# A change to a kernel

A Trainium2 kernel in raw Bass for eight cores. Each change is traced through the code before it is run; then its result is given, and at the end why.

## The inputs

From the reference program:

~~~python
kernel_name = 'mk_adj_preln_d4_adj_r2_cc2d4e'
~~~

The reference program's inputs, by name, type and shape, before any split over the cores:

~~~text
x: float32 [8, 1024, 128]
adj: float32 [8, 1024, 1024]
L0_gnn_eps: float32 [1]
L0_gnn_W1: float32 [128, 256]
L0_gnn_b1: float32 [256]
L0_gnn_W2: float32 [256, 128]
L0_gnn_b2: float32 [128]
L1_gnn_W: float32 [128, 128]
L1_gnn_b: float32 [128]
L2_gnn_W_q: float32 [128, 128]
L2_gnn_W_k: float32 [128, 128]
L2_gnn_W_v: float32 [128, 128]
L2_gnn_W_e: float32 [8, 1]
L2_gnn_W_o: float32 [128, 128]
L3_gnn_W: float32 [4, 128, 128]
L3_gnn_w1: float32 [4, 128]
L3_gnn_b1: float32 [4]
L3_gnn_w2: float32 [4, 128]
L3_gnn_b2: float32 [4]
L3_gnn_alpha: float32 [4]
L3_gnn_bias: float32 [4, 128]
~~~

## The kernel

This version passes the check below. Parts that the changes do not touch are left out, as marked.

~~~python
from contextlib import ExitStack
import numpy as np
import concourse.bass as bass
from concourse import mybir
F32 = mybir.dt.float32
BF16 = mybir.dt.bfloat16
I32 = mybir.dt.int32
ALU = mybir.AluOpType
ACT = mybir.ActivationFunctionType
AX = mybir.AxisListType
P = 128
MASKED = -1.0e30
PENALTY = 1.0e9
LN_EPS = 1e-5
TINY = 1e-20
LEAK = 0.2
def graph_layers(nc, x_in, adj_rows, adj_cols, early_in, late_in, w3_rows_in, out, scratch, shifts, rho_row, sizes):
    _, T, D = x_in.shape
    N = T * P
    C1, H, H3 = sizes["hidden"] // P, sizes["heads"], sizes["gat_heads"]
    HD = D // H
    HALF = 512
    NH = N // HALF
    PARTS = 3
    KS = 6 * HD
    RING = 8
    SCALE = float(HD) ** -0.5
    HT = T // 2
    LN_ACT = T - 2
    WARM = (10, 14, 20, 14, 4, 18, 3)
    assert D == P and NH == 2 and H == 8 and T == 8 and H3 == 4
    uses, count = {}, [0] * 4
    def use(unit, *key):
        uses[key] = (unit, count[unit])
        count[unit] += 1
    use(0, "agg", 0)
    use(1, "hid", 0)
    use(0, "hid", 1)
    use(1, "mlp", 0)
    use(0, "mlp", 1)
    use(2, "amax")
    use(1, "agg", 1)
    use(0, "lin1", 0)
    use(1, "lin1", 1)
    use(2, "hT", 2)
    use(3, "q")
    use(0, "k")
    use(1, "v")
    DIRECT = 2
    MAX_ORDER = [0, 2, 3, 4, 1, 5, 6, 7]
    for h in range(H):
        for i, t in enumerate(MAX_ORDER):
            use((h * T + i + 2) % 4, "max", h, t)
        if h == 5:
            use(2, "maxT", 0)
    use(3, "maxT", 1)
    FOLDS = 6
    fold_order = []
    for h in range(H):
        fold_order += [(h - 1, 1), (h - 1, 2), (h, 0), (h - 1, 3), (h - 1, 4), (h - 1, 5)] if h else [(h, 0)]
    fold_order += [(H - 1, step) for step in range(1, FOLDS)]
    use(2, "pv", 0)
    use(3, "pv", 1)
    BLOCKS = [(j, g) for j in range(T) for g in range(2)]
    HG = H // 2
    for j, g in BLOCKS:
        for h in range(HG * g, HG * g + HG):
            use(h % 2, "score", j, h)
    for k in range(NH):
        use(k, "oN", k)
    for k in range(NH):
        use(2 + k, "oT", k)
    for k in range(NH):
        use(k, "wo", k)
    use(2, "hT", 3)
    use(3, "f12")
    use(2, "f2t")
    use(2, "f2b")
    use(2, "ca")
    for t in range(T):
        use((t + 1) % 2, "fts", t)
    use(3, "rho")
    for c in range(T // 2):
        use(3, "base", c)
    for h in range(H3):
        use(h % 2, "acc", h)
    VW = P + 1
    ACC_W = VW + 1
    ACC_PARTS = [(0, 1, 2), (3, 4, 5), (6, 7)]
    with ExitStack() as ctx:
        def sb(name, shape, dt=F32):
            return ctx.enter_context(nc.sbuf_tensor(name, shape, dt))
        def sem(name):
            return ctx.enter_context(nc.semaphore(name))
        U = [ctx.enter_context(nc.psum_tensor(f"U{i}", [P, N], F32)) for i in range(4)]
        fields = {}
        def pack(tensor, widths):
            at = 0
            for name, width in widths.items():
                fields[name] = tensor[:, at:at + width]
                at += width
            assert at == tensor.shape[1]
# ... lines 103 to 124 left out
        mask0 = sb("mask0", [P, N], BF16)
        kh = [adjB[:, h, N:2 * N] for h in range(H)]
        maskN = [mask0[:, :]] + [adjB[:, t - 1, 0:N] for t in range(1, T)]
        val, expo, elu_total = adjN[:, 4, :], adjN[:, 5, :], adjN[:, 6, :]
# ... lines 129 to 133 left out
        stacks = sb("stacks", [P, 2 * H * N], BF16)
        qs = stacks[:, 0:H * N].rearrange("p (h n) -> p h n", h=H)
        ks = stacks[:, H * N:].rearrange("p (h n) -> p h n", h=H)
        s32 = stacks[:, :].bitcast(F32)
        V_END = T * H3 * VW
# ... lines 139 to 146 left out
        misc = sb("misc", [P, 3 * N])
        parts = misc[:, :].bitcast(BF16).rearrange("p (s k n) -> p s k n", s=2, k=PARTS)
        va = sb("va", [P, T, H, 32])
        xin = sb("xin", [P, T, P])
# ... lines 151 to 158 left out
        RD = len(rd)
# ... lines 160 to 178 left out
        setup_pool = sem("setup_pool")
        setup_dve = sem("setup_dve")
        u12_ready = sem("u12_ready")
        w3a_ready = sem("w3a_ready")
        rows_in = [sem(f"rows_in{i}") for i in range(T)]
        cols_in = [sem(f"cols_in{i}") for i in range(T)]
        adj_max = sem("adj_max")
        adj_sum = sem("adj_sum")
        plain_sum = sem("plain_sum")
        mask_ready = sem("mask_ready")
        x_based = sem("x_based")
        x_stored = sem("x_stored")
        out_ready = sem("out_ready")
        full = [sem(f"full{i}") for i in range(4)]
        free = [sem(f"free{i}") for i in range(4)]
        own_dve = sem("own_dve")
        passed = sem("passed")
        mneg_ready = sem("mneg_ready")
        ln_var = sem("ln_var")
        ln_rstd = sem("ln_rstd")
        ln_coef = sem("ln_coef")
        h_ready = sem("h_ready")
        h_rest = sem("h_rest")
        deg_ok = sem("deg_ok")
        deg_power = sem("deg_power")
        parts_own = sem("parts_own")
        parts_ready = sem("parts_ready")
        parts_out = sem("parts_out")
        k_head = sem("k_head")
        stacked = sem("stacked")
        folded = sem("folded")
        shift_out = sem("shift_out")
        shift_in = [sem(f"shift_in{c}") for c in range(2)]
        half_out = sem("half_out")
        ones_row = sem("ones_row")
        m0_ready = sem("m0_ready")
        pm_ready = sem("pm_ready")
        pm_used = sem("pm_used")
        weights = sem("weights")
        pv_half = sem("pv_half")
        tile_used = sem("tile_used")
        f2_part = sem("f2_part")
        rho_small = sem("rho_small")
        rho_clipped = sem("rho_clipped")
        rho_out = sem("rho_out")
        rho_in = [sem(f"rho_in{h}") for h in range(H3)]
        decays = sem("decays")
        d_ready = sem("d_ready")
        k_ready = sem("k_ready")
        hb_ready = sem("hb_ready")
        rd_ready = sem("rd_ready")
        mixed = sem("mixed")
        ones_col = sem("ones_col")
        acc_part = sem("acc_part")
        val_ready = sem("val_ready")
        exp_ready = sem("exp_ready")
        elu_done = sem("elu_done")
        block = ctx.enter_context(nc.Block())
        def wait_full(eng, *key):
            u, n = uses[key]
            eng.wait_ge(full[u], n + 1)
            return U[u]
        def wait_free(*key):
            u, n = uses[key]
            nc.tensor.wait_ge(free[u], n + 1)
            return U[u]
        def wait_read(eng, *key):
            u, n = uses[key]
            eng.wait_ge(free[u], n + 2)
        def wait_fold(eng, h, step):
            eng.wait_ge(folded, fold_order.index((h, step)) + 1)
        def apart(eng):
            eng.sem_inc(passed, 1)
        def wait_normalised(eng, i, t):
            if t < LN_ACT:
                eng.wait_ge(h_ready, i * LN_ACT + t + 1)
            else:
                eng.wait_ge(h_rest, i + 1)
        def freed(ins, *key):
            return ins.then_inc(free[uses[key][0]], 1)
        def filled(ins, *key):
            return ins.then_inc(full[uses[key][0]], 1)
        E0 = T * H
        W0 = T * H + T
        def sums_of(h, part):
            u, at = (U[h % 2], (part[0] // 3) * HALF) if part[0] < 6 else (U[2], (h % 2) * HALF)
            return u[:, at:at + len(part) * ACC_W].rearrange("p (t c) -> p t c", c=ACC_W)[:, :, P]
        def acc_of(h, t):
            if t < 6:
                at = (t // 3) * HALF + (t % 3) * ACC_W
                return U[h % 2][:, at:at + VW]
            at = (h % 2) * HALF + (t - 6) * ACC_W
            return U[2][:, at:at + VW]
        @block.sync
        def _(sp):
            for k in range(2):
                c = slice(k * HT, (k + 1) * HT)
                sp.dma_start(xin[:, c, :], x_in[:, c, :]).then_inc(x_loaded[k], 16)
            sp.dma_start(early[:, :], early_in).then_inc(early_loaded, 16)
            for t in range(T):
                sp.dma_start(adjT[:, t, :], adj_cols[t]).then_inc(cols_in[t], 16)
            for t in range(T):
                sp.dma_start(adjN[:, t, :], adj_rows[t]).then_inc(rows_in[t], 16)
            sp.dma_start(late[:, :], late_in).then_inc(late_loaded, 16)
            sp.dma_start(ring[:, 2, :], w3_rows_in).then_inc(w3v_loaded, 16)
            for s in range(2):
                sp.wait_ge(parts_ready, s + 1)
                sp.dma_start(scratch[s].rearrange("k r n -> r k n"), parts[:, s, :, :]).then_inc(parts_out, 16)
            sp.wait_ge(parts_out, 32)
            for s, dst in ((0, qs), (1, ks)):
                src = scratch[s].rearrange("k (h d) n -> k d h n", h=H)
                order = (0, 0, 0, 1, 1, 2) if s == 0 else (0, 1, 2, 0, 1, 0)
                for i, k in enumerate(order):
                    sp.dma_start(dst[i * HD:(i + 1) * HD, :, :], src[k]).then_inc(stacked, 16)
            for c in range(2):
                wait_read(sp, "maxT", c)
                sp.dma_start(shifts[c * 4 * N:(c + 1) * 4 * N].rearrange("(k p) -> k p", p=P), mrow[:, c, :]).then_inc(shift_out, 16)
                sp.wait_ge(shift_out, 16 * c + 16)
                sp.dma_start(qs[KS:KS + 1, 4 * c:4 * c + 4, :].rearrange("a h n -> a (h n)"),
                             shifts[c * 4 * N:(c + 1) * 4 * N].unsqueeze(0)).then_inc(shift_in[c], 16)
            wait_read(sp, "rho")
            sp.dma_start(rho_row.rearrange("(k p) -> k p", p=P), rho_rows).then_inc(rho_out, 16)
            sp.wait_ge(rho_out, 16)
            for h in range(H3):
                sp.dma_start(rho[h], rho_row[h * N:(h + 1) * N].unsqueeze(0).to_broadcast([P, N])).then_inc(rho_in[h], 16)
            for k, part in enumerate(ACC_PARTS):
                c = slice(part[0], part[-1] + 1)
                sp.wait_ge(out_ready, k + 1)
                sp.dma_start(out[:, c, :], elu_total.rearrange("p (t d) -> p t d", t=T)[:, c, :]).then_inc(x_stored, 16)
            sp.wait_ge(x_stored, len(ACC_PARTS) * 16)
        @block.gpsimd
        def _(pool):
            nc.gpsimd.memset(ident[:, :], 0.0).then_inc(setup_pool, 1)
            nc.gpsimd.memset(one, 1.0).then_inc(setup_pool, 1)
            nc.gpsimd.memset(mhalf, -0.5).then_inc(setup_pool, 1)
            nc.gpsimd.memset(minus_one, -1.0).then_inc(setup_pool, 1)
            pool.wait_ge(setup_pool, 4)
            nc.gpsimd.affine_select(out=ident[:, :], in_=ident[:, :], compare_op=ALU.not_equal, fill=1.0,
                                    base=0, pattern=[[-1, P]], channel_multiplier=1).then_inc(setup_pool, 1)
            pool.wait_ge(setup_pool, 5)
            def norm(k, between=None):
                for half in range(2):
                    c = slice(half * HT, half * HT + HT)
                    pool.wait_ge(ln_var, 2 * k + half + 1)
                    nc.gpsimd.tensor_tensor(rstd[:, c], ve[:, c], mhalf[:, c], ALU.pow).then_inc(ln_rstd, 1)
                    if half == 0 and between:
                        between()
            def degree_power(k):
                c = slice(k * HT, (k + 1) * HT)
                pool.wait_ge(deg_ok, k + 1)
                nc.gpsimd.tensor_tensor(dpos[:, c], degc[:, c], mhalf[:, c], ALU.pow).then_inc(deg_power, 1)
            norm(0)
            pool.wait_ge(ln_rstd, 2)
            nc.gpsimd.memset(ks[KS:KS + 1, :, :], 1.0).then_inc(ones_row, 1)
            pool.wait_ge(ones_row, 1)
            wait_normalised(pool, 0, LN_ACT - 1)
# ... lines 335 to 338 left out
            norm(2)
            for s, (name, src) in enumerate((("q", tmpT), ("k", m0))):
                wait_read(pool, name)
                nc.gpsimd.tensor_tensor(src[:, :], src[:, :], parts[:, s, 0, :], ALU.subtract).then_inc(parts_own, 1)
                pool.wait_ge(parts_own, 2 * s + 1)
                apart(pool)
                nc.gpsimd.tensor_copy(parts[:, s, 1, :], src[:, :]).then_inc(parts_own, 1)
                pool.wait_ge(parts_own, 2 * s + 2)
                nc.gpsimd.tensor_tensor(parts[:, s, 2, :], src[:, :], parts[:, s, 1, :], ALU.subtract).then_inc(parts_ready, 1)
            for j in range(T):
                if j:
                    pool.wait_ge(pm_ready, j)
                else:
                    pool.wait_ge(parts_ready, 2)
                apart(pool)
# ... lines 354 to 373 left out
        def _(act):
            def normalise(k, src):
                for t in range(LN_ACT):
                    if t % HT == 0:
                        act.wait_ge(ln_coef, 2 * k + t // HT + 1)
                    nc.scalar.activation(hN[:, t, :], src[:, t, :], ACT.Relu, bias=nm[:, t:t + 1],
                                         scale=rstd[:, t:t + 1]).then_inc(h_ready, 1)
            def to_sbuf(dst, *key):
                u = wait_full(act, *key)
                freed(nc.scalar.activation(dst, u[:, :], ACT.Copy), *key)
            def to_sbuf_halves(dst, *key):
                u = wait_full(act, *key)
                nc.scalar.activation(dst[:, 0:HALF], u[:, 0:HALF], ACT.Copy).then_inc(half_out, 1)
                freed(nc.scalar.activation(dst[:, HALF:N], u[:, HALF:N], ACT.Copy), *key)
            def row_sum(t):
                act.wait_ge(rows_in[t], 16)
                nc.scalar.activation(dump, adjN[:, t, :], ACT.Copy, accum_out=asum[:, t:t + 1]).then_inc(plain_sum, 1)
                act.wait_ge(plain_sum, t + 1)
            def exp_sum(t):
                act.wait_ge(adj_max, t + 1)
                nc.scalar.activation(dump, adjN[:, t, :], ACT.Exp, bias=namax[:, t:t + 1],
                                     accum_out=esum[:, t:t + 1]).then_inc(adj_sum, 1)
                act.wait_ge(adj_sum, t + 1)
            def shift_row(c):
                u = wait_full(act, "maxT", c)
                freed(nc.scalar.activation(mrow[:, c, :], u[0:4 * T, 0:P], ACT.Copy), "maxT", c)
            normalise(0, xin)
            for t in range(3):
                row_sum(t)
            to_sbuf_halves(tmpT, "agg", 0)
            row_sum(3)
            act.wait_ge(early_loaded, 16)
            for c in range(C1):
                u = wait_full(act, "hid", c)
                freed(nc.scalar.activation(hid[:, c, :], u[:, :], ACT.Relu, bias=b1c[:, c:c + 1]), "hid", c)
            for t in range(HT, T):
                row_sum(t)
            to_sbuf(amT[:, :], "amax")
            normalise(1, x)
            for t in range(T):
                exp_sum(t)
            to_sbuf_halves(tmpT, "agg", 1)
            nc.scalar.activation(va[:, :, :, HD:32], one.unsqueeze(1).unsqueeze(1).to_broadcast([P, T, H, 32 - HD]), ACT.Copy)
            normalise(2, x)
            to_sbuf_halves(hT, "hT", 2)
            u = wait_full(act, "q")
            nc.scalar.activation(parts[:, 0, 0, :], u[:, :], ACT.Copy, scale=SCALE)
            freed(nc.scalar.activation(tmpT[:, :], u[:, :], ACT.Copy, scale=SCALE), "q")
            u = wait_full(act, "v")
            freed(nc.scalar.activation(va[:, :, :, 0:HD], u[:, :].rearrange("p (t h d) -> p t h d", t=T, h=H), ACT.Copy), "v")
            for h in range(H):
                if h >= 2:
                    wait_fold(act, h - 2, FOLDS - 1)
                for t in MAX_ORDER:
                    if t >= DIRECT:
                        to_sbuf(folds[:, h % 2, t - DIRECT, :], "max", h, t)
                if h == 5:
                    shift_row(0)
            shift_row(1)
            for b, (j, g) in enumerate(BLOCKS):
                for h4 in range(HG):
                    n = b * HG + h4
                    wait_read(act, "score", j, HG * g + h4)
                    nc.scalar.activation(ring[:, n % RING, :], ring[:, n % RING, :], ACT.Exp).then_inc(weights, 1)
            for k in range(NH):
                u = wait_full(act, "pv", 1)
                c = slice(k * HALF, (k + 1) * HALF)
                ins = nc.scalar.activation(hT[:, c], u[:, c], ACT.Copy)
                if k == 0:
                    ins.then_inc(pv_half, 1)
                else:
                    freed(ins, "pv", 1)
            def exp_adj(j):
                act.wait_ge(d_ready, j + 1)
                act.wait_ge(tile_used, E0 + j - RING + 1)
                nc.scalar.activation(ring[:, j, :], adjT[:, j, :], ACT.Exp).then_inc(weights, 1)
            def penalty(j):
                act.wait_ge(weights, E0 + j + 1)
                nc.scalar.activation(adjT[:, j, :], adjT[:, j, :], ACT.Exp, scale=PENALTY).then_inc(k_ready, 1)
            exp_adj(0)
            for k in range(NH):
                u = wait_full(act, "oT", k)
                freed(nc.scalar.activation(hT[:, k * HALF:(k + 1) * HALF], u[:, 0:HALF], ACT.Copy), "oT", k)
            for j in range(1, 4):
                exp_adj(j)
            normalise(3, x)
            to_sbuf_halves(hT, "hT", 3)
            for j in range(4, T):
                exp_adj(j)
            nc.scalar.activation(vals[:, :, :, P], one.unsqueeze(1).to_broadcast([P, T, H3]), ACT.Copy).then_inc(ones_col, 1)
            wait_read(act, "f2b")
            nc.scalar.activation(td[:, :, :], f2m[:, :, :], ACT.Exp)
            nc.scalar.activation(dj[:, :, :], f2m[:, :, :], ACT.Exp, scale=LEAK).then_inc(decays, 1)
            nc.scalar.activation(rhoN[:, :, :].rearrange("p h t -> p t h"), f1x[:, :, :], ACT.Exp, scale=-(1.0 - LEAK)).then_inc(rho_small, 1)
            penalty(0)
            u = wait_full(act, "rho")
            freed(nc.scalar.activation(rho_rows, u[0:H3 * T, 0:P], ACT.Copy), "rho")
            for j in range(1, T):
                penalty(j)
            def scaled_rho(h, j):
                n = h * T + j
                if n >= RD:
                    act.wait_ge(mixed, n - RD + 1)
                else:
                    act.wait_ge(decays, 1)
                if j == 0:
                    act.wait_ge(rho_in[h], 16)
                nc.scalar.activation(rd[n % RD], rho[h], ACT.Copy, scale=dj[:, j, h:h + 1]).then_inc(rd_ready, 1)
            def elu_exp(h):
                act.wait_ge(val_ready, h + 1)
                if h:
                    act.wait_ge(elu_done, h)
                nc.scalar.activation(expo, val, ACT.Exp, bias=minus_one).then_inc(exp_ready, 1)
            for h in range(H3):
                for j in range(T):
# ... lines 489 to 491 left out
                    if h == 0 and j == 3:
                        act.wait_ge(tile_used, W0)
                        freed(nc.scalar.activation(caT[:, :], U[2][:, :], ACT.Copy), "ca")
            h = H3 - 1
            elu_exp(h - 1)
            act.wait_ge(elu_done, h)
            for k, part in enumerate(ACC_PARTS):
                c = slice(part[0] * P, (part[-1] + 1) * P)
                act.wait_ge(val_ready, h + 1 + k)
                nc.scalar.activation(expo[:, c], val[:, c], ACT.Exp, bias=minus_one).then_inc(exp_ready, 1)
        @block.tensor
        def _(pe):
            for i in range(4):
                pe.sem_inc(free[i], 1)
            pe.wait_ge(setup_pool, 5)
            def half(ap, i):
                return ap[:, i * HALF:(i + 1) * HALF]
            def halves(u, lhsT, rhs, second=None):
                for i in range(NH):
                    if i and second:
                        second()
                    last = pe.matmul(half(u, i), lhsT, half(rhs, i), start=True, stop=True)
                return last
            def made(*key):
                wait_read(pe, *key)
            def half_made(i):
                pe.wait_ge(half_out, i + 1)
            def aggregate(i, diag):
                u = wait_free("agg", i)
                for m in range(T):
                    if i == 0:
                        pe.wait_ge(cols_in[m], 16)
                    wait_normalised(pe, i, m)
                    for k in range(NH):
                        pe.matmul(half(u, k), hN[:, m, :], half(adjT[:, m, :], k), start=(m == 0), stop=False, skip_group_check=True)
                    last = pe.matmul(u[:, m * P:(m + 1) * P], hN[:, m, :], diag, start=False, stop=(m == T - 1), skip_group_check=True)
                filled(last, "agg", i)
            def features_up(k, *key):
                u = wait_free(*key)
                for t in range(T):
                    if t == HT:
                        keep_clock(WARM[4])
                    wait_normalised(pe, k, t)
                    last = pe.transpose(u[:, t * P:(t + 1) * P], hN[:, t, :], ident[:, :])
                filled(last, *key)
            def keep_clock(count):
                for _ in range(count):
                    pe.matmul(U[3][:, 0:P], ident[:, :], ident[:, :], start=True, stop=True)
            keep_clock(WARM[0])
            pe.wait_ge(setup_dve, 1)
# ... lines 542 to 544 left out
            for c in range(C1):
                u = wait_free("hid", c)
                filled(halves(u, w1[:, c * P:(c + 1) * P], tmpT, None if c else lambda: made("agg", 0)), "hid", c)
            for k in range(2):
                for c in range(C1):
# ... lines 550 to 552 left out
                    for t in range(HT):
                        n = k * HT + t
                        last = pe.matmul(u[:, t * P:(t + 1) * P], hid[:, c, n * P:(n + 1) * P], w2[:, c, :],
                                         start=(c == 0 and t == 0), stop=(c == C1 - 1), skip_group_check=True)
                filled(last, "mlp", k)
            u = wait_free("amax")
# ... lines 559 to 563 left out
            aggregate(1, ident[:, :])
            pe.wait_ge(late_loaded, 16)
            half_made(1)
            for k in range(2):
                u = wait_free("lin1", k)
                if k:
                    made("agg", 1)
                for t in range(HT):
                    n = k * HT + t
                    last = pe.matmul(u[:, t * P:(t + 1) * P], tmpT[:, n * P:(n + 1) * P], wT[:, 0, :], start=True, stop=True)
                filled(last, "lin1", k)
            keep_clock(WARM[2])
            features_up(2, "hT", 2)
            half_made(2)
            u = wait_free("k")
            filled(halves(u, wT[:, 2, :], hT, lambda: made("hT", 2)), "k")
            u = wait_free("q")
            filled(halves(u, wT[:, 1, :], hT), "q")
            u = wait_free("v")
            for t in range(T):
                last = pe.matmul(u[:, t * P:(t + 1) * P], hT[:, t * P:(t + 1) * P], wT[:, 3, :], start=True, stop=True)
            filled(last, "v")
            def turn_shifts(c):
                u = wait_free("maxT", c)
                pe.wait_ge(mneg_ready, c + 1)
                apart(pe)
                filled(pe.transpose(u[0:4 * T, 0:P], mneg[:, 4 * c:4 * c + 4, :].rearrange("p h t -> p (h t)"), ident[:, :]), "maxT", c)
            made("q")
            for h in range(H):
                pe.wait_ge(k_head, h + 1)
                for t in MAX_ORDER:
                    u = wait_free("max", h, t)
                    for i in range(NH):
                        last = pe.matmul(half(u, i), parts[:, 0, 0, t * P:(t + 1) * P], half(kh[h], i), start=True, stop=t < DIRECT)
                    if t >= DIRECT:
                        if h == 0:
                            pe.wait_ge(mask_ready, t + 1)
                        for i in range(NH):
                            last = pe.matmul(half(u, i), identB[:, :], half(maskN[t], i), start=False, stop=True)
                    filled(last, "max", h, t)
                if h == 5:
                    turn_shifts(0)
            def attend(b, k):
                j, g = BLOCKS[b]
                pv = U[uses["pv", g][0]]
                if k == 0:
                    pe.wait_ge(weights, (b + 1) * HG)
                for h4 in range(HG):
                    last = pe.matmul(pv[32 * h4:32 * h4 + 32, k * HALF:(k + 1) * HALF], va[:, j, HG * g + h4, :],
                                     half(ring[:, (b * HG + h4) % RING, :], k),
                                     start=(j == 0), stop=(j == T - 1), tile_position=(0, 32 * h4), skip_group_check=True)
                if k == 1:
                    last.then_inc(tile_used, HG)
            pe.wait_ge(stacked, 192)
            pe.wait_ge(ones_row, 1)
            made("v")
            wait_free("pv", 0)
            for b, (j, g) in enumerate(BLOCKS):
                if j == 0:
                    pe.wait_ge(shift_in[g], 16)
                for h4 in range(HG):
                    h = HG * g + h4
                    u = wait_free("score", j, h)
                    filled(halves(u, ks[0:KS + 1, h, j * P:(j + 1) * P], qs[0:KS + 1, h, :]), "score", j, h)
                    if (b, h4) == (0, 1):
                        wait_free("maxT", 1)
                        keep_clock(WARM[5])
                        turn_shifts(1)
                    if (b, h4) == (0, 2):
                        wait_free("pv", 1)
                    if (b, h4) in ((0, 2), (0, 3), (1, 0), (1, 1)):
                        keep_clock(WARM[6])
                    if b and h4 >= 2:
                        attend(b - 1, h4 - 2)
            pe.wait_ge(tile_used, T * H - HG)
            pe.sem_inc(full[uses["pv", 0][0]], 1)
            attend(len(BLOCKS) - 1, 0)
            attend(len(BLOCKS) - 1, 1)
            pe.wait_ge(tile_used, T * H)
            pe.sem_inc(full[uses["pv", 1][0]], 1)
            for k in range(NH):
                u = wait_free("oN", k)
                for g, src in ((0, tmpT), (1, hT)):
                    if k == 0 and g == 1:
                        pe.wait_ge(pv_half, 1)
                    else:
                        made("pv", g)
                    for t in range(HT):
                        n = k * HT + t
                        last = pe.transpose(u[:, g * HALF + t * P:g * HALF + (t + 1) * P], src[:, n * P:(n + 1) * P], ident[:, :])
                filled(last, "oN", k)
            for k in range(NH):
# ... lines 656 to 660 left out
            for k in range(NH):
                u = wait_free("wo", k)
                made("oT", k)
                for t in range(HT):
                    n = k * HT + t
                    last = pe.matmul(u[:, t * P:(t + 1) * P], hT[:, n * P:(n + 1) * P], wT[:, 4, :], start=True, stop=True)
                filled(last, "wo", k)
            keep_clock(WARM[3])
            features_up(3, "hT", 3)
            half_made(3)
            def softmax_adj(j):
                u = wait_free("ca") if j == 0 else U[uses[("ca",)][0]]
                pe.wait_ge(weights, E0 + j + 1)
                for k in range(NH):
                    last = pe.matmul(half(u, k), hN[:, j, :], half(ring[:, j, :], k), start=(j == 0), stop=(j == T - 1),
                                     skip_group_check=True)
                last.then_inc(tile_used, 1)
            def features(t):
                u = wait_free("fts", t)
                filled(pe.matmul(u[:, 0:H3 * P], hT[:, t * P:(t + 1) * P], fields["w3"], start=True, stop=True), "fts", t)
            u = wait_free("f12")
            pe.wait_ge(u12_ready, 1)
            for t in range(T):
                if t == HT:
                    made("hT", 3)
                last = pe.matmul(u[:, t * 2 * H3:(t + 1) * 2 * H3], hT[:, t * P:(t + 1) * P], u12[:, :, :].rearrange("p k h -> p (k h)"),
                                 start=True, stop=True)
            filled(last, "f12")
            features(0)
# ... lines 690 to 693 left out
            u = wait_free("f2b")
            filled(pe.matmul(u[:, 0:H3], f2top.to_broadcast([H3, P]), ident[0:H3, 0:H3], start=True, stop=True), "f2b")
            for t in range(2, 4):
                softmax_adj(t - 2)
# ... lines 698 to 706 left out
            def base(c):
                u = wait_free("base", c)
                made("ca")
                pe.wait_ge(w3a_ready, 1)
                for i in range(2):
                    t = 2 * c + i
                    last = pe.matmul(half(u, i), caT[:, t * P:(t + 1) * P], w3a, start=True, stop=True)
                filled(last, "base", c)
            def weigh(h, j, t):
                return pe.matmul(acc_of(h, t), ring[:, j, t * P:(t + 1) * P], vals[:, j, h, :],
                                 start=(j == 0 and t in (0, 3, 6)), stop=(j == T - 1), skip_group_check=True)
            LAST_J = 5
            pe.wait_ge(ones_col, 1)
            for h in range(H3):
                wait_free("acc", h)
                for j in range(LAST_J if h == H3 - 1 else T):
                    pe.wait_ge(mixed, h * T + j + 1)
                    for t in range(T):
                        if j == 0 and t == 6:
                            if h < 2:
                                made("ca")
                            else:
                                pe.wait_ge(val_ready, h - 1)
                        last = weigh(h, j, t)
# ... lines 731 to 740 left out
        def _(dve):
            V = nc.vector
            steps = [0]
            def own(ins):
                steps[0] += 1
                ins.then_inc(own_dve, 1)
                dve.wait_ge(own_dve, steps[0])
            def own_freed(ins, *key):
                freed(ins, *key)
                wait_read(dve, *key)
            def layer_norm(i, src, ready=None, with_degree=False):
                def coefficients(k):
                    c = slice(k * HT, k * HT + HT)
                    dve.wait_ge(ln_rstd, 2 * i + k + 1)
                    if with_degree:
                        dve.wait_ge(deg_power, k + 1)
                        own(V.tensor_tensor(dinv[:, c], deg[:, c], dpos[:, c], ALU.mult))
                        own(V.tensor_tensor(rstd[:, c], rstd[:, c], dinv[:, c], ALU.mult))
                    V.scalar_tensor_tensor(nm[:, c], mv[:, c, 0], -1.0, rstd[:, c], ALU.mult, ALU.mult).then_inc(ln_coef, 1)
                for k in range(2):
                    if ready:
                        ready(k)
                    if k:
                        coefficients(k - 1)
                    for t in range(k * HT, k * HT + HT):
                        last = V.bn_stats(st[:, t, :], src[:, t, :])
                    own(last)
                    apart(dve)
                    for t in range(k * HT, k * HT + HT):
                        last = V.bn_aggr(mv[:, t, :], st[:, t, :])
                    own(last)
                    c = slice(k * HT, k * HT + HT)
                    V.tensor_scalar(ve[:, c], mv[:, c, 1], LN_EPS, None, ALU.add).then_inc(ln_var, 1)
                coefficients(1)
                dve.wait_ge(ln_coef, 2 * i + 2)
                for t in range(LN_ACT, T):
                    ins = V.tensor_scalar(hN[:, t, :], src[:, t, :], rstd[:, t:t + 1], nm[:, t:t + 1], ALU.mult, ALU.add)
                own(ins)
                V.tensor_scalar(hN[:, LN_ACT:T, :], hN[:, LN_ACT:T, :], 0.0, None, ALU.max).then_inc(h_rest, 1)
            def half_nodes(u):
                return u[:, 0:HALF].rearrange("p (t d) -> p t d", t=HT)
            def set_diagonal(k):
                dve.wait_ge(x_loaded[k], 16)
                if k:
                    dve.wait_ge(early_loaded, 16)
                    dve.wait_ge(setup_pool, 5)
                    own(V.tensor_scalar(oneE, epsc, 1.0, None, ALU.add))
                    V.tensor_scalar(identE[:, :], ident[:, :], oneE, None, ALU.mult).then_inc(setup_dve, 1)
# ... lines 789 to 791 left out
            def degrees(k):
                c = slice(k * HT, (k + 1) * HT)
                dve.wait_ge(plain_sum, (k + 1) * HT)
                own(V.tensor_scalar(deg[:, c], asum[:, c], 1.0, None, ALU.add))
                V.tensor_scalar(degc[:, c], deg[:, c], 1e-30, None, ALU.max).then_inc(deg_ok, 1)
                own(V.tensor_scalar(deg[:, c], deg[:, c], 0.0, None, ALU.is_gt))
# ... lines 798 to 803 left out
            def add_mlp(k):
                u = wait_full(dve, "mlp", k)
                c = slice(k * HT, (k + 1) * HT)
                own_freed(V.tensor_tensor(x[:, c, :], xin[:, c, :], half_nodes(u), ALU.add), "mlp", k)
                if k:
                    degrees(1)
            dve.wait_ge(x_based, 1)
            layer_norm(1, x, ready=add_mlp, with_degree=True)
            dve.wait_ge(late_loaded, 16)
            dve.wait_ge(w3v_loaded, 16)
            own(V.tensor_scalar(wneg, wec, -1.0, None, ALU.mult))
            own(V.tensor_tensor(wabs, wec, wneg, ALU.max))
            own(V.tensor_scalar(wabs, wabs, TINY, None, ALU.max))
            own(V.tensor_scalar(wpos, wec, 0.0, None, ALU.max))
            own(V.tensor_scalar(signf[:, :], wec, 0.0, float(N), ALU.is_lt, ALU.mult))
            own(V.tensor_copy(signi[:, :], signf[:, :]))
            own(V.tensor_scalar(oma, alc, -1.0, 1.0, ALU.mult, ALU.add))
            for i in range(2):
                own(V.tensor_tensor(utmp[:, :, :], w3, w3v[:, i, :, :], ALU.mult))
                own(V.tensor_reduce(u12[:, i, :], utmp[:, :, :], AX.X, ALU.add))
            own(V.tensor_scalar(fields["b3"], fields["b3"], 1.0, None, ALU.add))
            dve.sem_inc(u12_ready, 1)
            sign = [dve.value_load(signi[0:1, h:h + 1], min_val=0, max_val=N) for h in range(H // 2)]
            for t in range(T):
                dve.wait_ge(adj_sum, max(t, 1))
                if t:
                    dve.wait_ge(mask_ready, t)
                V.tensor_scalar(maskN[t], adjN[:, t, :], 0.0, MASKED, ALU.is_equal, ALU.mult).then_inc(mask_ready, 1)
            dve.wait_ge(adj_sum, T)
            V.reciprocal(re, esum)
            def add_lin1(k):
                c = slice(k * HT, (k + 1) * HT)
                u = wait_full(dve, "lin1", k)
                for t in range(HT):
                    n = k * HT + t
                    ins = V.scalar_tensor_tensor(hN[:, n, :], u[:, t * P:(t + 1) * P], dinv[:, n:n + 1], bgr, ALU.mult, ALU.add)
                own_freed(ins, "lin1", k)
                own(V.scalar_tensor_tensor(x[:, c, :], hN[:, c, :], 0.0, x[:, c, :], ALU.max, ALU.add))
            layer_norm(2, x, ready=add_lin1)
            sign += [dve.value_load(signi[0:1, h:h + 1], min_val=0, max_val=N) for h in range(H // 2, H)]
            u = wait_full(dve, "k")
            own(V.tensor_copy(parts[:, 1, 0, :], u[:, :]))
            def head_keys(*heads):
                for h in heads:
                    V.tensor_scalar(kh[h], parts[:, 1, 0, :], headm[:, h:h + 1], None, ALU.mult).then_inc(k_head, 1)
            head_keys(0)
            freed(V.tensor_copy(m0[:, :], u[:, :]), "k")
            head_keys(1)
            def fold(h, step):
                width = HALF >> max(step - 1, 0)
                if step < 2:
                    wait_read(dve, "max", h, DIRECT + 3 * step + 2)
                    f = folds[:, h % 2, 3 * step:3 * step + 3, :]
                else:
                    wait_fold(dve, h, step - 1)
                    f = folds[:, h % 2, 0:T - DIRECT, :]
                if step == FOLDS - 1:
                    ins = V.tensor_reduce(mx[:, h, DIRECT:T], f[:, :, 0:2 * width], AX.X, ALU.max)
                else:
                    ins = V.tensor_tensor(f[:, :, 0:width], f[:, :, 0:width], f[:, :, width:2 * width], ALU.max)
                ins.then_inc(folded, 1)
            def direct_max(h, t):
                u = wait_full(dve, "max", h, t)
                apart(dve)
                freed(V.tensor_tensor_reduce(u[:, :], u[:, :], maskN[t], 1.0, 3.0 * MASKED, ALU.add, ALU.max,
                                             mx[:, h, t:t + 1]), "max", h, t)
            def shifts_of(c):
                wait_fold(dve, 4 * c + 3, FOLDS - 1)
                wait_read(dve, "max", 4 * c + 3, DIRECT - 1)
                g = slice(4 * c, 4 * c + 4)
                own(V.tensor_tensor(mneg[:, g, :], wpos[:, g].unsqueeze(2).to_broadcast([P, 4, T]),
                                    amax.unsqueeze(1).to_broadcast([P, 4, T]), ALU.mult))
                own(V.tensor_tensor(mneg[:, g, :], mneg[:, g, :], mx[:, g, :], ALU.add))
                V.tensor_scalar(mneg[:, g, :], mneg[:, g, :], -1.0, None, ALU.mult).then_inc(mneg_ready, 1)
            for h in range(H):
                direct_max(h, 0)
                if h:
                    fold(h - 1, 1)
                    fold(h - 1, 2)
                else:
                    head_keys(2, 3)
                direct_max(h, 1)
                fold(h, 0)
                if h == 0:
                    head_keys(4, 5)
                if h == 1:
                    head_keys(6, 7)
                if h:
                    fold(h - 1, 3)
                    fold(h - 1, 4)
                    fold(h - 1, 5)
                if h == 4:
                    shifts_of(0)
            for step in range(1, FOLDS):
                fold(H - 1, step)
            shifts_of(1)
            def pm_done(j):
                wait_read(dve, "score", j, H - 2)
                wait_read(dve, "score", j, H - 1)
                dve.sem_inc(pm_used, 1)
            for b, (j, g) in enumerate(BLOCKS):
                dve.wait_ge(pm_ready, j + 1)
                for h in range(HG * g, HG * g + HG):
                    n = b * HG + h % HG
                    u = wait_full(dve, "score", j, h)
                    if n >= RING:
                        dve.wait_ge(tile_used, n - RING + 1)
                    ins = V.scalar_tensor_tensor(ring[:, n % RING, :], pm[:, bass.ds(sign[h] + (j % 2) * 2 * N, N)],
                                                 wabs[:, h:h + 1], u[:, :], ALU.mult, ALU.add)
                    freed(ins, "score", j, h)
                    if b and h % HG == 1 and BLOCKS[b - 1][1]:
                        pm_done(BLOCKS[b - 1][0])
            pm_done(T - 1)
            u = wait_full(dve, "pv", 0)
            freed(V.tensor_copy(tmpT[:, :], u[:, :]), "pv", 0)
            V.tensor_tensor(w3a.rearrange("p (h n) -> p h n", h=H3), w3, oma.unsqueeze(2).to_broadcast([P, H3, P]), ALU.mult).then_inc(w3a_ready, 1)
            for k in range(NH):
                u = wait_full(dve, "oN", k)
                o4 = u[:, :].rearrange("p (g t h d) -> p g t h d", g=2, t=HT, h=4)
                own(V.reciprocal(rden[:, :, :, :], o4[:, :, :, :, HD]))
                for g in range(2):
                    ins = V.tensor_tensor(hN[:, k * HT:(k + 1) * HT, g * 4 * HD:(g + 1) * 4 * HD].rearrange("p t (h d) -> p t h d", h=4),
                                          o4[:, g, :, :, 0:HD], rden[:, g, :, :].unsqueeze(3).to_broadcast([P, HT, 4, HD]), ALU.mult)
                own_freed(ins, "oN", k)
            def add_wo(k):
                u = wait_full(dve, "wo", k)
                c = slice(k * HT, (k + 1) * HT)
                own_freed(V.tensor_tensor(x[:, c, :], x[:, c, :], half_nodes(u), ALU.add), "wo", k)
            layer_norm(3, x, ready=add_wo)
            def features(t):
                u = wait_full(dve, "fts", t)
                freed(V.tensor_copy(vals[:, t, :, 0:P], u[:, 0:H3 * P].rearrange("p (h d) -> p h d", h=H3)), "fts", t)
# ... lines 936 to 954 left out
            def base(c):
                u = wait_full(dve, "base", c)
                dve.wait_ge(hb_ready, 2 * c + 2)
                for i in range(2):
                    t = 2 * c + i
                    ins = V.scalar_tensor_tensor(hb[:, t, :], u[:, i * HALF:(i + 1) * HALF], re[:, t:t + 1], hb[:, t, :], ALU.mult, ALU.add)
                freed(ins, "base", c)
            x_of = x[:, :, :].rearrange("p t d -> p (t d)")
            def normalise_part(h, part):
                t0, n = part[0], len(part)
                own(V.reciprocal(r1[:, h, t0:t0 + n], sums_of(h, part)))
                own(V.tensor_scalar(r1[:, h, t0:t0 + n], r1[:, h, t0:t0 + n], alc[:, h:h + 1], None, ALU.mult))
                for t in part:
                    ins = V.scalar_tensor_tensor(val[:, t * P:(t + 1) * P], acc_of(h, t)[:, 0:P], r1[:, h, t:t + 1],
                                                 hb[:, t, h * P:(h + 1) * P], ALU.mult, ALU.add)
                return ins
            def elu(h):
                dve.wait_ge(exp_ready, h + 1)
                own(V.scalar_tensor_tensor(expo, expo, 1.0, val, ALU.min, ALU.max))
                V.scalar_tensor_tensor(x_of, expo, 1.0 / H3, x_of, ALU.mult, ALU.add).then_inc(elu_done, 1)
# ... lines 975 to 994 left out
            dve.wait_ge(elu_done, h)
            for k, part in enumerate(ACC_PARTS):
                dve.wait_ge(acc_part, k + 1)
                normalise_part(h, part).then_inc(val_ready, 1)
# ... lines 999 to 1002 left out
def kernel(**inputs):
# ... lines 1004 to 1010 left out
    def by_rows(w):
        return w.reshape(-1, P, w.shape[-1]).transpose(1, 0, 2).reshape(P, -1)
    def same(v):
        return _np.broadcast_to(v.reshape(1, -1), (P, v.size))
    early = {"w1": a["L0_gnn_W1"], "w2": by_rows(a["L0_gnn_W2"]), "b1": a["L0_gnn_b1"].reshape(-1, P).T,
             "b2": same(a["L0_gnn_b2"]), "eps": same(a["L0_gnn_eps"])}
# ... lines 1017 to 1035 left out
    given = {name: nc.dram_tensor(name, v.shape, _mybir.dt.from_np(v.dtype), kind="ExternalInput").ap() for name, v in per_graph[0].items()}
    out = nc.dram_tensor("out_x", (P, tiles, width), _mybir.dt.float32, kind="ExternalOutput").ap()
    scratch = nc.dram_tensor("scratch_qk_parts", (2, 3, width, nodes), _mybir.dt.bfloat16, kind="Internal").ap()
    shifts = nc.dram_tensor("scratch_shifts", (sizes["heads"] * nodes,), _mybir.dt.bfloat16, kind="Internal").ap()
    rho_row = nc.dram_tensor("scratch_rho", (sizes["gat_heads"] * nodes,), _mybir.dt.float32, kind="Internal").ap()
    graph_layers(nc, given["x_tiles"], given["adj_rows"], given["adj_cols"], given["early"], given["late"], given["w3_rows"],
                 out, scratch, shifts, rho_row, sizes)
    r = _run(nc, per_graph, core_ids=list(range(graphs)))
    return _np.stack([r.results[g]["out_x"].transpose(1, 0, 2).reshape(nodes, width) for g in range(graphs)])
~~~

## The check

Each version is built for the chip and then run in the instruction-level simulator with its race detector on. The run must end, and the outputs must be finite and agree with the reference within bounds. A version can fail by a data race, a semaphore race, a deadlock, NaN or inf, wrong values, a read of memory that it has not written, or a refusal by the build. The simulator fills memory that was never written with NaN and refuses most reads of bytes that still belong to an earlier tile.

## Change 1, to the kernel above

~~~diff
--- before.py
+++ after.py
@@ -55,6 +55,7 @@
             use(2, "maxT", 0)
     use(3, "maxT", 1)
     FOLDS = 6
+    KEYED = 3
     fold_order = []
     for h in range(H):
         fold_order += [(h - 1, 1), (h - 1, 2), (h, 0), (h - 1, 3), (h - 1, 4), (h - 1, 5)] if h else [(h, 0)]
@@ -205,6 +206,9 @@
         parts_ready = sem("parts_ready")
         parts_out = sem("parts_out")
         k_head = sem("k_head")
+        high_ready = sem("high_ready")
+        high_out = sem("high_out")
+        high_stacked = sem("high_stacked")
         stacked = sem("stacked")
         folded = sem("folded")
         shift_out = sem("shift_out")
@@ -281,15 +285,23 @@
                 sp.dma_start(adjN[:, t, :], adj_rows[t]).then_inc(rows_in[t], 16)
             sp.dma_start(late[:, :], late_in).then_inc(late_loaded, 16)
             sp.dma_start(ring[:, 2, :], w3_rows_in).then_inc(w3v_loaded, 16)
+            Q_ORDER, K_ORDER = (0, 0, 0, 1, 1, 2), (0, 1, 2, 0, 1, 0)
+            def stack(s, i):
+                src = scratch[s].rearrange("k (h d) n -> k d h n", h=H)
+                return sp.dma_start((qs, ks)[s][i * HD:(i + 1) * HD, :, :], src[(Q_ORDER, K_ORDER)[s][i]])
+            sp.wait_ge(high_ready, 2)
+            for s in (1, 0):
+                sp.dma_start(scratch[s, 0], parts[:, s, 0, :]).then_inc(high_out, 16)
+            sp.wait_ge(high_out, 32)
+            for s in (1, 0):
+                stack(s, 0).then_inc(high_stacked, 16)
             for s in range(2):
                 sp.wait_ge(parts_ready, s + 1)
-                sp.dma_start(scratch[s].rearrange("k r n -> r k n"), parts[:, s, :, :]).then_inc(parts_out, 16)
+                sp.dma_start(scratch[s, 1:PARTS].rearrange("k r n -> r k n"), parts[:, s, 1:PARTS, :]).then_inc(parts_out, 16)
             sp.wait_ge(parts_out, 32)
-            for s, dst in ((0, qs), (1, ks)):
-                src = scratch[s].rearrange("k (h d) n -> k d h n", h=H)
-                order = (0, 0, 0, 1, 1, 2) if s == 0 else (0, 1, 2, 0, 1, 0)
-                for i, k in enumerate(order):
-                    sp.dma_start(dst[i * HD:(i + 1) * HD, :, :], src[k]).then_inc(stacked, 16)
+            for s in range(2):
+                for i in range(1, 6):
+                    stack(s, i).then_inc(stacked, 16)
             for c in range(2):
                 wait_read(sp, "maxT", c)
                 sp.dma_start(shifts[c * 4 * N:(c + 1) * 4 * N].rearrange("(k p) -> k p", p=P), mrow[:, c, :]).then_inc(shift_out, 16)
@@ -417,7 +429,7 @@
             normalise(2, x)
             to_sbuf_halves(hT, "hT", 2)
             u = wait_full(act, "q")
-            nc.scalar.activation(parts[:, 0, 0, :], u[:, :], ACT.Copy, scale=SCALE)
+            nc.scalar.activation(parts[:, 0, 0, :], u[:, :], ACT.Copy, scale=SCALE).then_inc(high_ready, 1)
             freed(nc.scalar.activation(tmpT[:, :], u[:, :], ACT.Copy, scale=SCALE), "q")
             u = wait_full(act, "v")
             freed(nc.scalar.activation(va[:, :, :, 0:HD], u[:, :].rearrange("p (t h d) -> p t h d", t=T, h=H), ACT.Copy), "v")
@@ -590,11 +602,16 @@
                 filled(pe.transpose(u[0:4 * T, 0:P], mneg[:, 4 * c:4 * c + 4, :].rearrange("p h t -> p (h t)"), ident[:, :]), "maxT", c)
             made("q")
             for h in range(H):
-                pe.wait_ge(k_head, h + 1)
+                if h < KEYED:
+                    pe.wait_ge(k_head, h + 1)
+                    queries, keys = parts[:, 0, 0, :], kh[h]
+                else:
+                    pe.wait_ge(high_stacked, 32)
+                    queries, keys = qs[0:HD, h, :], ks[0:HD, h, :]
                 for t in MAX_ORDER:
                     u = wait_free("max", h, t)
                     for i in range(NH):
-                        last = pe.matmul(half(u, i), parts[:, 0, 0, t * P:(t + 1) * P], half(kh[h], i), start=True, stop=t < DIRECT)
+                        last = pe.matmul(half(u, i), queries[:, t * P:(t + 1) * P], half(keys, i), start=True, stop=t < DIRECT)
                     if t >= DIRECT:
                         if h == 0:
                             pe.wait_ge(mask_ready, t + 1)
@@ -614,7 +631,7 @@
                                      start=(j == 0), stop=(j == T - 1), tile_position=(0, 32 * h4), skip_group_check=True)
                 if k == 1:
                     last.then_inc(tile_used, HG)
-            pe.wait_ge(stacked, 192)
+            pe.wait_ge(stacked, 160)
             pe.wait_ge(ones_row, 1)
             made("v")
             wait_free("pv", 0)
@@ -842,7 +859,8 @@
             layer_norm(2, x, ready=add_lin1)
             sign += [dve.value_load(signi[0:1, h:h + 1], min_val=0, max_val=N) for h in range(H // 2, H)]
             u = wait_full(dve, "k")
-            own(V.tensor_copy(parts[:, 1, 0, :], u[:, :]))
+            V.tensor_copy(parts[:, 1, 0, :], u[:, :]).then_inc(high_ready, 1)
+            dve.wait_ge(high_ready, 1)
             def head_keys(*heads):
                 for h in heads:
                     V.tensor_scalar(kh[h], parts[:, 1, 0, :], headm[:, h:h + 1], None, ALU.mult).then_inc(k_head, 1)
@@ -881,13 +899,9 @@
                     fold(h - 1, 1)
                     fold(h - 1, 2)
                 else:
-                    head_keys(2, 3)
+                    head_keys(2)
                 direct_max(h, 1)
                 fold(h, 0)
-                if h == 0:
-                    head_keys(4, 5)
-                if h == 1:
-                    head_keys(6, 7)
                 if h:
                     fold(h - 1, 3)
                     fold(h - 1, 4)
~~~

### Trace

1. The diff, hunk by hunk.
   - `KEYED = 3` is a new constant.
   - Semaphores `high_ready`, `high_out` and `high_stacked` are new.
   - SP: after `high_ready` 2 it stores `parts[:, s, 0, :]` to `scratch[s, 0]`, waits `high_out` 32, and loads slot 0 of `ks` and `qs` (`high_stacked`). Later it stores only pieces 1 and 2, then loads slots 1 to 5 (`stacked`).
   - ACT: the `q` copy into `parts[:, 0, 0, :]` increments `high_ready`.
   - PE: heads 3 to 7 use `qs[0:HD, h, :]` and `ks[0:HD, h, :]` after `high_stacked` 32. The score phase waits `stacked` 160.
   - DVE: the `k` copy into `parts[:, 1, 0, :]` increments `high_ready` and is followed by `dve.wait_ge(high_ready, 1)` in place of `own`.
   - DVE: `head_keys` runs for heads 0, 1 and 2 only.

2. Do the semaphore totals match the SP and PE waits? `high_ready` gets one increment from ACT and one from DVE, so `sp.wait_ge(high_ready, 2)` needs both. `high_out` gets 2 x 16 = 32 and `high_stacked` 2 x 16 = 32. `stacked` gets 2 sources x 5 slots x 16 = 160. Each of these waits asks for the full total, so partial DMA increments cannot satisfy it early. The Trainium skill says on its DMA page that only the full count shows that all data landed, which suits these waits.

3. Is every DRAM byte written before it is read? Slot 0 reads `scratch[s, 0]` after `high_out` 32. For `i = 1..5`, `Q_ORDER` gives pieces 0, 0, 1, 1, 2 and `K_ORDER` gives 1, 2, 0, 1, 0. Piece 0 is covered by `high_out` 32, and pieces 1 and 2 by `sp.wait_ge(parts_out, 32)`. The second store names `scratch[s, 1:PARTS]`, disjoint from piece 0. No overlap remains.

4. Do the new matmul operands hold the same product? `HD` is 128 / 8 = 16. `stack(s, 0)` puts rows `d` = 0..15 of every head at partitions 0:16 of the stack, laid out `[d, h, n]`. Head 3 multiplies `qs[0:16, 3, t*128:(t+1)*128]` by a half of `ks[0:16, 3, :]`, shape 16 x 128 against 16 x 512, both bf16 and both starting at partition 0. The old form used 128 rows with `kh[h]` zeroed outside the head by `headm`, so the nonzero terms agree. Head 7 uses the same partitions with another free offset. The output still goes to `U` halves of 512 fp32, one bank each. The mask matmul accumulates onto all 128 output partitions as before. The values stand.

5. Could PE stop for ever? Heads 0, 1 and 2 wait `k_head` 1, 2, 3. DVE gives two before the loop, and `head_keys(2)` comes after `direct_max(0, 0)`. That first direct maximum needs only head 0, whose key is already made. Head 3 waits on SP transfers that need `high_ready` 2 and nothing from the maxima. SP reaches that wait after input loads only. There is no cycle.

6. May the early stack loads overwrite live bytes? The printed alias `s32` covers `stacks`; the fields made from it are partly left out. The printed `vals` uses come after the scores. The ones row sits at partition 96, outside 0:16. Nothing printed collides; the hidden aliases cannot be judged.

7. Are `kh[3]` to `kh[7]` still read? The PE branch reads `kh[h]` only for `h < 3`. Printed readers of those keys are gone together with the writers. `maskN` lies in the other half of each `adjB` row, so it is unaffected.

8. Does the replacement for `own` on DVE still wait for the copy? Before, `own` incremented `own_dve`, which only DVE increments, and waited for the exact step count. Now the lines are `V.tensor_copy(parts[:, 1, 0, :], u[:, :]).then_inc(high_ready, 1)` and `dve.wait_ge(high_ready, 1)`. The value 1 can come from DVE's copy or from ACT's `parts[:, 0, 0, :]` activation. The question is whether something orders ACT's increment after DVE's copy.

9. PE fills `k` in `U[0]`, then does `u = wait_free("q")` and fills `q` in `U[3]`. `wait_free("q")` concerns `U[3]`, not the readers of `k`. ACT does `wait_full(act, "q")` and then runs the activation; it waits for nothing that DVE does after `k` is full. PE's order only makes `q` full after `k` is full. A DVE that starts late, for example still in `value_load` or finishing `layer_norm(2, ...)`, may still be copying when ACT increments. Nothing holds ACT back.

10. The trip by hand: DVE starts the copy with `high_ready` at 0. In one order DVE's completion makes it 1 and the wait is right. In the other ACT makes it 1 first, the wait passes, and `head_keys(0)` reads `parts[:, 1, 0, :]` while the copy is in its pipeline. The Trainium skill states on its VectorE page that the DRAIN after every DVE op does not make a same-engine read after write safe and that a semaphore removes the stale read. So a data race hangs from the same wait.

11. Which order is likely? ACT begins only after PE's two further `q` matmuls, and its activation covers 1024 columns, so DVE's increment probably comes first in simulated time. The values may then be right. The ambiguity remains: the wait at 1 has two unordered increments that can meet it.

12. Do the other waits share this fault? `parts_own` and `parts_ready` are incremented only by Pool in the printed lines, and `k_head` only by DVE. SP's wait for 2 is met only by both increments together. The DVE wait at 1 is the sole place.

13. Weighing: the DMA chain, the counts and the new matmuls hold. The fault is the shared `high_ready`, where ACT's unordered increment can meet the wait meant for DVE's copy. A semaphore race is the forecast, with the data race on `parts[:, 1, 0, :]` as its consequence.

Verdict before the run: it fails with a semaphore race (chance of passing: 9 in 100).

### Result

The version failed with a semaphore race.

~~~text
SemaphoreRace: Activation (I-335) increments semaphore 154:high_ready from 1 to 2 and is not ordered after DVE (I-2404)'s wait for it >= 1, which can be met by DVE (I-2402) (incremented it to 1) and also by this update: on hardware the wait may pass after either.
~~~

## Trying a fix

Steps 8 to 10 of the trace found this fault: semaphore 154, `high_ready`, is raised to 1 by DVE's `k` copy (I-2402), DVE's wait for 1 is I-2404, and ACT's `q` copy (I-335) raises it to 2 unordered. The repair can give DVE's wait a count that only DVE raises, while SP still learns of both copies.

~~~diff
--- before.py
+++ after.py
@@ -860,6 +860,6 @@
             sign += [dve.value_load(signi[0:1, h:h + 1], min_val=0, max_val=N) for h in range(H // 2, H)]
             u = wait_full(dve, "k")
-            V.tensor_copy(parts[:, 1, 0, :], u[:, :]).then_inc(high_ready, 1)
-            dve.wait_ge(high_ready, 1)
+            own(V.tensor_copy(parts[:, 1, 0, :], u[:, :]))
+            dve.sem_inc(high_ready, 1)
             def head_keys(*heads):
                 for h in heads:
~~~

`own` waits on `own_dve`, which DVE alone raises, so the copy is complete before `head_keys(0)` reads it and before `dve.sem_inc(high_ready, 1)` runs. SP's wait for 2 still needs both engines, and no wait at 1 remains. The kernel already uses this form for `u12_ready`. The remaining risk is a fault hidden behind the first: the stack slots are now written earlier, and fields made from `s32` on left-out lines may still be in use there. Chance of passing: 77 in 100.

The patched version passed the check.

The run confirms that a DVE wait on `own_dve` closes the race; the patched version was not run on a chip. The patch cures the fault and gives up no part of the change. The forecast's "the stack slots are now written earlier" holds for slot 0 only, since slots 1 to 5 still follow `parts_out` 32. Its "which DVE alone raises" holds for the printed lines. The risk that it saw in fields made from `s32` rests on left-out lines, and the passing run met no such fault.

## Why change 1 failed

The deciding rule is this: for a wait for at least a count, an increment that the wait did not count is safe when it is ordered after the wait, or after the increments that the wait counted. ACT's is ordered after neither. The rule's first half comes from the message. Before the change `own(...)` protected these lines: in the printed lines only DVE increments `own_dve`, against an exact step count.

A chip could be harmed. If ACT increments first, `head_keys(0)` may start before the copy has landed. That order was not run.

The trace in hindsight. The forecast was right, by the right cause. Steps 8 to 10 decide it, and the message bears out step 11: DVE came first.

Step 9 is false in "finishing `layer_norm(2, ...)`". Its last instruction increments `h_rest`, and PE waits for `h_rest` 3 before the transposes of tiles 6 and 7, hence before `k` and `q`. Pending `value_load`s or the copy itself remain possible.

Step 7 is false in "`maskN` lies in the other half of each `adjB` row": `maskN[0]` is `mask0`, and only rows 0 to 6 hold the rest. Its conclusion stands.

Steps 4 and 6 rested on left-out lines (`headm`, the `s32` fields); the patched version's pass answers them for the simulator. The data race of step 10 is gone there, since DVE waits for its own copy.

To carry over. When a change replaces an engine's private completion semaphore by one that a second engine also increments, check each wait below the full total: an equal increment of the second engine that the wait is not meant to count can stand in for the intended one, unless it is ordered after that wait, or after the increments that the wait is meant to count.
